# A change to a kernel

A Trainium2 kernel in raw Bass. Each change is traced through the code before it is run; then its result is given, and at the end why.

## The inputs

From the reference program:

~~~python
kernel_name = 'mk_gnn_preln_d1_gnn_r8_0468a0'
_drawn_inputs = setup_inputs
def setup_inputs(seed: int=0):
    np.random.seed(seed)
    _w = jnp.asarray
    def _rec_inputs():
        import jax
        import jax.numpy as jnp
        _gk = jax.random.key(seed)
        x = -0.0003713 + 1 * jax.random.normal(jax.random.fold_in(_gk, 1), (12500, 128), jnp.float32)
        _s = jax.random.randint(jax.random.fold_in(_gk, 2), (100000,), 0, 12500, jnp.int32)
        _d = jax.random.randint(jax.random.fold_in(_gk, 3), (100000,), 0, 12500, jnp.int32)
        _loop = jnp.arange(12500, dtype=jnp.int32)
        src = jnp.concatenate([_s, _d, _loop])
        dst = jnp.concatenate([_d, _s, _loop])
        _o = jnp.argsort(dst, stable=True)
        src = src[_o]
        dst = dst[_o]
        return (x, src, dst)
    x, src, dst = _rec_inputs()
    def _L0_gnn_setup():
        import jax, jax.numpy as jnp
        import numpy as np
        N = 12500
        E = 75000
        D_IN = 128
        D = 128
        L = 3
        def gru_cell(m, h, w_ih, w_hh, b_ih, b_hh):
            gi = m @ w_ih.T + b_ih
            gh = h @ w_hh.T + b_hh
            ir, iz, inn = jnp.split(gi, 3, axis=-1)
            hr, hz, hn = jnp.split(gh, 3, axis=-1)
            r = jax.nn.sigmoid(ir + hr)
            z = jax.nn.sigmoid(iz + hz)
            n = jnp.tanh(inn + r * hn)
            return (1.0 - z) * n + z * h
        key = jax.random.key(seed)
        ks = jax.random.split(key, 10)
        s = 1.0 / np.sqrt(D)
        x = jax.random.normal(ks[0], (N, D_IN), dtype=jnp.float32)
        edge_index = jax.random.randint(ks[1], (2, E), 0, N, dtype=jnp.int64)
        lin_w = jax.random.normal(ks[2], (D, D_IN), dtype=jnp.float32) * (1.0 / np.sqrt(D_IN))
        lin_b = jnp.zeros((D,), dtype=jnp.float32)
        weight = jax.random.normal(ks[3], (L, D, D), dtype=jnp.float32) * s
        w_ih = jax.random.normal(ks[4], (3 * D, D), dtype=jnp.float32) * s
        w_hh = jax.random.normal(ks[5], (3 * D, D), dtype=jnp.float32) * s
        b_ih = jnp.zeros((3 * D,), dtype=jnp.float32)
        b_hh = jnp.zeros((3 * D,), dtype=jnp.float32)
        return {'x': x, 'lin_w': lin_w, 'lin_b': lin_b, 'weight': weight, 'w_ih': w_ih, 'w_hh': w_hh, 'b_ih': b_ih, 'b_hh': b_hh, 'edge_index': edge_index}
    _L0_gnn_all = _L0_gnn_setup()
    _L0_gnn_in = {k: v for k, v in _L0_gnn_all.items() if k in ('lin_w', 'lin_b', 'weight', 'w_ih', 'w_hh', 'b_ih', 'b_hh')}
    del _L0_gnn_all
    return {'x': x, 'src': src, 'dst': dst, 'L0_gnn_lin_w': _L0_gnn_in['lin_w'], 'L0_gnn_lin_b': _L0_gnn_in['lin_b'], 'L0_gnn_weight': _L0_gnn_in['weight'], 'L0_gnn_w_ih': _L0_gnn_in['w_ih'], 'L0_gnn_w_hh': _L0_gnn_in['w_hh'], 'L0_gnn_b_ih': _L0_gnn_in['b_ih'], 'L0_gnn_b_hh': _L0_gnn_in['b_hh']}
def setup_inputs(seed=0):
    import zlib
    import numpy as np
    out = dict(_drawn_inputs(seed))
    spreads = {'L0_gnn_lin_b': (0.0, 0.1), 'L0_gnn_b_ih': (0.0, 0.1), 'L0_gnn_b_hh': (0.0, 0.1)}
    factors = {}
    for name, (base, spread) in spreads.items():
        noise = np.random.default_rng([zlib.crc32(name.encode()), seed]).standard_normal(out[name].shape)
        drawn = base * np.exp(spread * noise) if base else spread * noise
        out[name] = jnp.asarray(drawn.astype(out[name].dtype))
    for name, factor in factors.items():
        out[name] = (out[name] * factor).astype(out[name].dtype)
    return out
~~~

## The kernel

This version passes the check below. Lines that stand in the diff are not repeated here, as marked.

~~~python
from contextlib import ExitStack
import concourse.bass as bass
from concourse import mybir
# ... lines 4 to 16 stand in the diff
AX_X = mybir.AxisListType.X
F32 = mybir.dt.float32
I32 = mybir.dt.int32
RMAX = bass.bass_isa.ReduceOp.max
FAR = 1 << 20
PLAN_STEPS = 6
# ... lines 23 to 32 stand in the diff
        def sem(name):
            return ctx.enter_context(nc.semaphore(name))
        hT = sb("hT", [P, NPAD])
# ... lines 36 to 41 stand in the diff
        node_iota = sb("node_iota", [P, W])
        ident = sb("ident", [P, P])
        wih = sb("wih", [P, 3 * P])
        whh = sb("whh", [P, 3 * P])
        lin = sb("lin", [P, P])
        wmsg = sb("wmsg", [P, LAYERS * P])
        bias = sb("bias", [P, 3 + 3 + 1])
# ... lines 49 to 57 stand in the diff
        s_ext = sem("group_extremes_on_each_partition")
        s_allext = sem("group_extremes_over_all")
        s_plan = sem("plan_steps")
# ... lines 61 to 69 stand in the diff
        s_rstd = sem("rstd_ready")
        s_xn = sem("x_normed")
        s_xT = sem("x_transposed")
# ... lines 73 to 82 stand in the diff
        s_oh = sem("onehot_ready")
        s_sum = sem("group_summed")
        s_add = sem("group_added")
        s_xrel = sem("extra_destinations_shifted")
        s_xoh = sem("extra_onehot_ready")
        s_xsum = sem("extra_window_summed")
        s_xadd = sem("extra_window_added")
        s_gate = sem("gate_products")
        s_r = sem("r_ready")
        s_z = sem("z_ready")
        s_rh = sem("r_times_hn")
        s_npre = sem("n_preactivation")
        s_n = sem("n_ready")
        s_zero = sem("sums_cleared")
        s_blend = sem("blend_steps")
        s_h = sem("h_new_ready")
        s_m = sem("messages_ready")
        s_mc = sem("tile_left_psum")
        s_mst = sem("messages_stored")
# ... lines 102 to 133 stand in the diff
        xonehot = sb("xonehot", [P, GC, W])
        gr = sb("gr", [P, TN])
        gz = sb("gz", [P, TN])
        gn = sb("gn", [P, TN])
        npre = sb("npre", [P, TN])
        blend = sb("blend", [P, TN])
# ... lines 140 to 158 stand in the diff
            layer_program(LAYERS - 1, True)
# ... lines 160 to 196 stand in the diff
                                    pattern=[[-1, P]], channel_multiplier=1).then_inc(s_const, 1)
            nc.gpsimd.iota(iota_i[:], [[1, W]], base=0, channel_multiplier=0).then_inc(s_const, 1)
            nc.gpsimd.iota(group_i[:], [[1, NG]], base=1, channel_multiplier=0).then_inc(s_const, 1)
            nc.gpsimd.iota(tile_end_i[:], [[0, 1]], base=TN, channel_multiplier=TN).then_inc(s_const, 1)
# ... lines 201 to 221 stand in the diff
                with pool.Fori(0, STEPS) as i:
                    for h in range(IDX_HALVES):
                        pool.wait_ge(s_idx[h], 16 * (layer * STEPS + i + 1))
                        for r in range(RING):
                            g = layer * NG + (i * IDX_HALVES + h) * RING + r
                            pool.wait_ge(s_sum, g + 1 - RING + SUM_CREDIT)
                            pool.sem_inc(s_started, 1)
                            for c in range(GC):
                                k = r * GC + c
                                nc.gpsimd.indirect_dma_start(
                                    out=rows[:, r, c, :], out_offset=None, in_=messages[layer],
                                    in_offset=bass.IndirectOffsetOnAxis(ap=idx[:, h, k:k + 1], axis=0),
# ... lines 234 to 261 stand in the diff
                    t = layer * NT + tile
                    if last:
                        act.dma_start(blocks(xres[:]), tile_rows(x, tile * TN)).then_inc(s_xres, 16)
                    act.wait_ge(s_gate, 4 * t + 1)
                    nc.scalar.activation(gr[:], GATE_R, ACT.Sigmoid, bias=bias_rz[:, 0:1]).then_inc(s_r, 1)
                    act.wait_ge(s_npre, t + 1)
                    nc.scalar.activation(gn[:], npre[:], ACT.Tanh, bias=bias[:, 2:3]).then_inc(s_n, 1)
                    act.wait_ge(s_gate, 4 * t + 4)
                    nc.scalar.activation(gz[:], GATE_Z, ACT.Sigmoid, bias=bias_rz[:, 1:2]).then_inc(s_z, 1)
                    nc.scalar.copy(aggT[:, bass.ds(tile * TN, TN)], zeros[:]).then_inc(s_zero, 1)
                    if last:
                        act.wait_ge(s_mc, t + 1 + 1)
                        act.dma_start(tile_rows(out, tile * TN), blocks(mst[:])).then_inc(s_outst, 16)
                        act.wait_ge(s_outst, 16 * (tile + 1))
                    else:
                        act.wait_ge(s_h, t + 1)
                        nc.scalar.copy(hT[:, bass.ds(tile * TN, TN)], hnew[:])
                        act.wait_ge(s_m, t + 1)
                        nc.scalar.copy(mst[:], MSG).then_inc(s_mc, 1)
                        act.wait_ge(s_mc, t + 1 + 1)
                        act.dma_start(tile_rows(messages[layer + 1], tile * TN), blocks(mst[:])
                                      ).then_inc(s_mst, 16)
# ... lines 284 to 316 stand in the diff
                pe.wait_ge(s_add, groups_done + 1)
                for gate, bank, parts in ((0, GATE_R, "ih"), (2, GATE_HN, "h"), (2, GATE_IN, "i"), (1, GATE_Z, "ih")):
                    cols = slice(gate * P, (gate + 1) * P)
                    if "i" in parts:
                        mm = nc.tensor.matmul(bank, wih[:, cols], aggT[:, nodes], start=True, stop="h" not in parts)
                    if "h" in parts:
                        mm = nc.tensor.matmul(bank, whh[:, cols], hT[:, nodes], start="i" not in parts, stop=True)
                    mm.then_inc(s_gate, 1)
                pe.wait_ge(s_h, t + 1)
                pe.wait_ge(s_mc, t + 1)
                for b in range(TB):
                    cols = slice(b * P, (b + 1) * P)
                    if last:
                        mm = nc.tensor.transpose(MSG[:, cols], hnew[:, cols], ident[:])
                    else:
                        mm = nc.tensor.matmul(MSG[:, cols], hnew[:, cols], wmsg[:, bass.ds((layer + 1) * P, P)],
                                              start=True, stop=True)
                mm.then_inc(s_m, 1)
            extra = pe.alloc_register("extra_windows")
            pe.reg_mov(extra, 0)
            next_tile = pe.alloc_register("next_tile")
            def sum_group(layer, j, r):
                g = j * RING + r
                turn = layer * (NG // RING) + j
                pe.wait_ge(s_rows[r], 16 * GC * (turn + 1))
                windows = pe.value_load(plan[0:1, 1, bass.ds(g, 1)], min_val=1, max_val=NPAD // W)
                with pe.If(windows > 1):
                    with pe.Fori(1, windows):
                        pe.reg_add(extra, extra, 1)
                        pe.wait_ge(s_xoh, pe.snap(extra))
                        for c in range(GC):
                            mm = nc.tensor.matmul(XWINDOW, rows[:, r, c, :], xonehot[:, c, :],
                                                  start=(c == 0), stop=(c == GC - 1))
                        mm.then_inc(s_xsum, 1)
                pe.end_ifs()
                pe.wait_ge(s_oh, layer * NG + g + 1)
                for c in range(GC):
# ... lines 354 to 359 stand in the diff
                pe.reg_mov(next_tile, 0)
                with pe.Fori(0, NG // RING) as j:
                    for r in range(0, RING, 2):
                        sum_group(layer, j, r)
                        sum_group(layer, j, r + 1)
                        done = j * RING + r + 2
                        with pe.While(lambda: pe.value_load(
                                tile_ready[0:1, bass.ds(pe.snap(next_tile, min_val=0, max_val=NT), 1)]) <= done):
                            update_tile(layer, last, pe.snap(next_tile, min_val=0, max_val=NT - 1), layer * NG + done)
                            pe.reg_add(next_tile, next_tile, 1)
# ... lines 370 to 421 stand in the diff
            nc.vector.tensor_tensor(span[:], allext[0:1, 0, :], allext[0:1, 1, :], ALU.add).then_inc(s_plan, 1)
            dve.wait_ge(s_plan, 2)
            nc.vector.tensor_copy(plan[:, 0, :], lowest[0:1, :])
            nc.vector.tensor_copy(span_i[:], span[:]).then_inc(s_plan, 1)
            rel = edge_rel[:].rearrange("p (g c) -> p g c", c=GC)
            nc.vector.tensor_tensor(rel, rel, lowest[:].unsqueeze(2).to_broadcast([P, NG, GC]), ALU.subtract)
            nc.vector.scalar_tensor_tensor(needs[:], lowest[0:NT, :], tile_end[0:NT, 0:1], group_f[0:NT, :],
                                           ALU.is_lt, ALU.mult).then_inc(s_plan, 1)
            dve.wait_ge(s_plan, 4)
            nc.vector.tensor_scalar(windows_i[:], span_i[:], W.bit_length() - 1, None, ALU.logical_shift_right)
            nc.vector.tensor_reduce(needed[:], needs[:], AX_X, ALU.max).then_inc(s_plan, 1)
            dve.wait_ge(s_plan, 5)
            nc.vector.tensor_scalar(plan[:, 1, :], windows_i[:], 1, None, ALU.add).then_inc(s_plan, 1)
            nc.vector.tensor_copy(needed_i[:], needed[:]).then_inc(s_ready, 1)
# ... lines 436 to 444 stand in the diff
            dve.reg_mov(shifts, 0)
            next_tile = dve.alloc_register("next_tile")
            extra_low = dve.alloc_register("extra_window_low")
            columns = node_iota[:].unsqueeze(1).to_broadcast([P, GC, W])
            def window_onehot(out_, rel_):
                return nc.vector.tensor_tensor(out_, rel_.unsqueeze(2).to_broadcast([P, GC, W]), columns,
                                               ALU.is_equal)
            def make_onehot(layer, j, r):
                g = j * RING + r
                rel_g = edge_rel[:, bass.ds(g * GC, GC)]
                windows = dve.value_load(plan[0:1, 1, bass.ds(g, 1)], min_val=1, max_val=NPAD // W)
                with dve.If(windows > 1):
                    low = dve.value_load(plan[0:1, 0, bass.ds(g, 1)], min_val=0, max_val=NPAD - 1)
                    dve.reg_mov(extra_low, low)
                    dve.wait_ge(s_add, layer * NG + (j * RING + r - r % 2) + 1)
                    dve.reg_add(shifts, shifts, 1)
                    nc.vector.tensor_copy(xrel[:], rel_g).then_inc(s_xrel, 1)
                    with dve.Fori(1, windows):
                        dve.wait_ge(s_xrel, dve.snap(shifts))
                        dve.reg_add(shifts, shifts, 1)
                        nc.vector.tensor_scalar(xrel[:], xrel[:], -float(W), None, ALU.add).then_inc(s_xrel, 1)
                        dve.wait_ge(s_xrel, dve.snap(shifts))
                        window_onehot(xonehot[:], xrel[:]).then_inc(s_xoh, 1)
                        dve.reg_add(extra, extra, 1)
                        dve.wait_ge(s_xsum, dve.snap(extra))
                        dve.reg_add(extra_low, extra_low, W)
                        cols = aggT[:, bass.ds(dve.snap(extra_low, min_val=W, max_val=NPAD), W)]
                        nc.vector.tensor_tensor(cols, cols, XWINDOW, ALU.add).then_inc(s_xadd, 1)
                        dve.wait_ge(s_xadd, dve.snap(extra))
                dve.end_ifs()
                window_onehot(onehot[:, r % 2], rel_g).then_inc(s_oh, 1)
            def add_group(layer, j, r):
                g = j * RING + r
                low = dve.value_load(plan[0:1, 0, bass.ds(g, 1)], min_val=0, max_val=NPAD - 1)
                cols = aggT[:, bass.ds(low, W)]
                dve.wait_ge(s_sum, layer * NG + g + 1 + SUM_CREDIT)
                dve.wait_ge(s_add, layer * NG + g + 1)
                nc.vector.tensor_tensor(cols, cols, WINDOW[r % 2], ALU.add).then_inc(s_add, 1)
            def update_tile(layer, last, tile):
                t = layer * NT + tile
                nodes = bass.ds(tile * TN, TN)
                dve.wait_ge(s_gate, 4 * t + 2)
                dve.wait_ge(s_r, t + 1)
                nc.vector.scalar_tensor_tensor(blend[:], GATE_HN, bias[:, 5:6], gr[:], ALU.add, ALU.mult
                                               ).then_inc(s_rh, 1)
                dve.wait_ge(s_rh, t + 1)
                dve.wait_ge(s_gate, 4 * t + 3)
                nc.vector.tensor_tensor(npre[:], blend[:], GATE_IN, ALU.add).then_inc(s_npre, 1)
                dve.wait_ge(s_n, t + 1)
                nc.vector.tensor_tensor(blend[:], hT[:, nodes], gn[:], ALU.subtract).then_inc(s_blend, 1)
                dve.wait_ge(s_blend, 2 * t + 1)
                dve.wait_ge(s_z, t + 1)
                nc.vector.tensor_tensor(blend[:], blend[:], gz[:], ALU.mult).then_inc(s_blend, 1)
                dve.wait_ge(s_blend, 2 * t + 2)
                dve.wait_ge(s_mc, t + 1)
                nc.vector.tensor_tensor(hnew[:], blend[:], gn[:], ALU.add).then_inc(s_h, 1)
                dve.wait_ge(s_zero, t + 1)
                if last:
                    dve.wait_ge(s_m, t + 1)
                    dve.wait_ge(s_xres, 16 * (tile + 1))
                    nc.vector.tensor_tensor(mst[:], MSG, xres[:], ALU.add).then_inc(s_mc, 1)
            def layer_groups(layer, last):
                dve.reg_mov(next_tile, 0)
                with dve.Fori(0, NG // RING) as j:
                    for r in range(0, RING, 2):
                        make_onehot(layer, j, r)
                        make_onehot(layer, j, r + 1)
                        add_group(layer, j, r)
                        add_group(layer, j, r + 1)
                        done = j * RING + r + 2
                        with dve.While(lambda: dve.value_load(
                                tile_ready[0:1, bass.ds(dve.snap(next_tile, min_val=0, max_val=NT), 1)]) <= done):
                            update_tile(layer, last, dve.snap(next_tile, min_val=0, max_val=NT - 1))
                            dve.reg_add(next_tile, next_tile, 1)
            over_layers(dve, layer_groups)
def kernel(x, src, dst, L0_gnn_lin_w, L0_gnn_lin_b, L0_gnn_weight, L0_gnn_w_ih, L0_gnn_w_hh, L0_gnn_b_ih,
           L0_gnn_b_hh):
    import numpy as np
    import concourse.bacc as bacc
    from concourse.bass_utils import run_bass_kernel_spmd
# ... lines 525 to 531 stand in the diff
    edges = -(-E // unit) * unit
    def by_group(a, pad):
        whole = np.full(edges, pad, np.int32)
        whole[:E] = np.asarray(a)
        return np.ascontiguousarray(whole.reshape(edges // GE, P, GC).transpose(1, 0, 2).reshape(P, -1))
    def columns(b):
        return np.ascontiguousarray(np.asarray(b).reshape(-1, P).T)
# ... lines 539 to 545 stand in the diff
        "w_ihT": np.ascontiguousarray(np.asarray(L0_gnn_w_ih).T),
        "w_hhT": np.ascontiguousarray(np.asarray(L0_gnn_w_hh).T),
        "b_ih": columns(L0_gnn_b_ih),
        "b_hh": columns(L0_gnn_b_hh),
    }
# ... lines 551 to 558 stand in the diff
~~~

## The check

Each version is built for the chip and then run in the instruction-level simulator with its race detector on. The run must end, and the outputs must be finite and agree with the reference within bounds. A version can fail by a data race, a semaphore race, a deadlock, NaN or inf, wrong values, a read of memory that it has not written, or a refusal by the build. The simulator fills memory that was never written with NaN and refuses most reads of bytes that still belong to an earlier tile.

## Change 1, to the kernel above

~~~diff
--- before.py
+++ after.py
@@ -4,13 +4,15 @@
 P = 128
 LAYERS = 3
 EPS = 1e-5
-TN = 512
+TN = 256
 TB = TN // P
 GC = 8
 GE = GC * P
 W = 128
 RING = 4
 IDX_HALVES = 2
+PTN = 512
+PTB = PTN // P
 PRO = 5
 ALU = mybir.AluOpType
 ACT = mybir.ActivationFunctionType
@@ -23,10 +25,11 @@
 PLAN_STEPS = 6
 def gated_graph_layers(nc, x, src, dst, lin_wT, lin_b, weight, w_ihT, w_hhT, b_ih, b_hh, out, messages):
     NPAD = x.shape[0]
-    NT = NPAD // TN
+    NT = out.shape[0] // TN
+    PASSES = NPAD // (PTN * PRO)
     NG = src.shape[1] // GC
     STEPS = NG // (RING * IDX_HALVES)
-    assert NPAD % (TN * PRO) == 0 and NG % (RING * IDX_HALVES) == 0
+    assert NPAD % (PTN * PRO) == 0 and NG % (RING * IDX_HALVES) == 0 and out.shape[0] % TN == 0
     with ExitStack() as ctx:
         def sb(name, shape, dt=F32, scope=ctx):
             return scope.enter_context(nc.sbuf_tensor(name, shape, dt))
@@ -36,6 +39,8 @@
         aggT = sb("aggT", [P, NPAD + W])
         edge_src = sb("edge_src", [P, NG * GC], I32)
         edge_rel = sb("edge_rel", [P, NG * GC])
+        dst_i = sb("dst_i", [P, NG * GC], I32)
+        real_dst = dst_i[:].bitcast(F32)
         lowest = sb("lowest", [P, NG])
         plan = sb("plan", [1, 2, NG], I32)
         tile_ready = sb("tile_ready", [1, NT + 1], I32)
@@ -49,9 +54,25 @@
         bias_rz = sb("bias_rz", [P, 2])
         eps = sb("eps", [P, 1])
         zeros = sb("zeros", [P, TN])
-        psum = ctx.enter_context(nc.psum_tensor("psum", [P, 8, TN], F32))
+        idx = sb("idx", [P, IDX_HALVES, RING * GC], I32)
+        extremes = sb("extremes", [P, 2, NG])
+        allext = sb("allext", [P, 2, NG])
+        span = sb("span", [1, NG])
+        span_i = sb("span_i", [1, NG], I32)
+        windows_i = sb("windows_i", [1, NG], I32)
+        group_i = sb("group_i", [P, NG], I32)
+        group_f = sb("group_f", [P, NG])
+        tile_end_i = sb("tile_end_i", [P, 1], I32)
+        tile_end = sb("tile_end", [P, 1])
+        needs = sb("needs", [NT, NG])
+        needed = sb("needed", [NT, 1])
+        needed_i = sb("needed_i", [NT, 1], I32)
+        iota_i = sb("iota_i", [P, W], I32)
+        psum = ctx.enter_context(nc.psum_tensor("psum", [P, 8, PTN], F32))
         SUM_CREDIT = IDX_HALVES * RING
-        s_edges = sem("edges_loaded")
+        s_brz = sem("bias_rz_ready")
+        s_src = sem("src_loaded")
+        s_dstl = sem("dst_loaded")
         s_w = sem("weights_loaded")
         s_const = sem("constants_made")
         s_dst = sem("destination_steps")
@@ -61,9 +82,10 @@
         s_ready = sem("tile_ready_column")
         s_readyrow = sem("tile_ready_row")
         s_agg0 = sem("aggT_zero")
-        s_x = [sem(f"x_loaded_{s}") for s in range(PRO)]
+        s_xl = [sem(f"x_loaded_{i}") for i in range(PASSES)]
+        s_x = sem("x_passes_loaded")
+        s_seen = sem("statistics_seen")
         s_started = sem("groups_started")
-        s_seen = sem("statistics_seen")
         s_bn = sem("statistics_ready")
         s_var = sem("variance_ready")
         s_std = sem("std_ready")
@@ -73,10 +95,9 @@
         s_u = sem("relu_ready")
         s_lin = sem("linear_ready")
         s_h0 = sem("h0_ready")
-        s_h0T = sem("h0_in_hT")
         s_m0 = sem("first_messages_ready")
         s_m0c = sem("first_messages_copied")
-        s_m0free = sem("first_messages_free")
+        s_h0T = [sem(f"h0_in_hT_{s}") for s in range(PRO)]
         s_m0st = [sem(f"first_messages_stored_{s}") for s in range(PRO)]
         s_idx = [sem(f"indices_loaded_{h}") for h in range(IDX_HALVES)]
         s_rows = [sem(f"rows_gathered_{r}") for r in range(RING)]
@@ -102,32 +123,15 @@
         s_xres = sem("residual_loaded")
         s_outst = sem("out_stored")
         pro = ctx.enter_context(ExitStack())
-        xin = sb("xin", [P, PRO, TB, P], F32, pro)
-        stats = sb("stats", [P, PRO, TB, 6], F32, pro)
-        meanvar = sb("meanvar", [P, PRO, TB, 2], F32, pro)
-        std = sb("std", [P, PRO, TB], F32, pro)
-        rstd = sb("rstd", [P, PRO, TB], F32, pro)
-        u = sb("u", [P, PRO, TN], F32, pro)
-        h0 = sb("h0", [P, PRO, TN], F32, pro)
-        m0 = sb("m0", [P, PRO, TN], F32, pro)
-        allext = sb("allext", [P, 2, NG], F32, pro)
-        span = sb("span", [1, NG], F32, pro)
-        span_i = sb("span_i", [1, NG], I32, pro)
-        windows_i = sb("windows_i", [1, NG], I32, pro)
-        group_i = sb("group_i", [P, NG], I32, pro)
-        group_f = sb("group_f", [P, NG], F32, pro)
-        tile_end_i = sb("tile_end_i", [P, 1], I32, pro)
-        tile_end = sb("tile_end", [P, 1], F32, pro)
-        needs = sb("needs", [NT, NG], F32, pro)
-        needed = sb("needed", [NT, 1], F32, pro)
-        needed_i = sb("needed_i", [NT, 1], I32, pro)
-        iota_i = sb("iota_i", [P, W], I32, pro)
+        stats = sb("stats", [P, PRO, PTB, 6], F32, pro)
+        meanvar = sb("meanvar", [P, PRO, PTB, 2], F32, pro)
+        std = sb("std", [P, PRO, PTB], F32, pro)
+        rstd = sb("rstd", [P, PRO, PTB], F32, pro)
+        xn = sb("xn", [P, PRO, PTN], F32, pro)
+        u = sb("u", [P, PRO, PTN], F32, pro)
+        h0 = sb("h0", [P, PRO, PTN], F32, pro)
+        m0 = sb("m0", [P, PRO, PTN], F32, pro)
         pro.close()
-        assert 2 * NG * GC + 2 * NG <= NPAD
-        dst_i = aggT[:, 0:NG * GC].bitcast(I32)
-        negdst = aggT[:, NG * GC:2 * NG * GC]
-        extremes = aggT[:, 2 * NG * GC:2 * NG * GC + 2 * NG].rearrange("p (k g) -> p k g", k=2)
-        idx = sb("idx", [P, IDX_HALVES, RING * GC], I32)
         rows = sb("rows", [P, RING, GC, P])
         onehot = sb("onehot", [P, 2, GC, W])
         xrel = sb("xrel", [P, GC])
@@ -140,19 +144,29 @@
         hnew = sb("hnew", [P, TN])
         mst = sb("mst", [P, TN])
         xres = sb("xres", [P, TN])
-        GATE_R, GATE_HN, GATE_IN, GATE_Z = (psum[:, b, :] for b in range(4))
+        GATE_R, GATE_HN, GATE_IN, GATE_Z = (psum[:, b, 0:TN] for b in range(4))
         WINDOW = [psum[:, 4 + b, 0:W] for b in range(2)]
         XWINDOW = psum[:, 6, 0:W]
-        MSG = psum[:, 7, :]
-        def tile_rows(dram, row0):
-            return dram[bass.ds(row0, TN), :].rearrange("(b p) d -> p b d", p=P)
+        MSG = psum[:, 7, 0:TN]
+        def tile_rows(dram, row0, n=TN):
+            return dram[bass.ds(row0, n), :].rearrange("(b p) d -> p b d", p=P)
         def blocks(ap):
-            return ap.rearrange("p (b d) -> p b d", b=TB)
+            return ap.rearrange("p (b d) -> p b d", d=P)
         def staggered(*stages):
             for step in range(PRO + len(stages) - 1):
                 for k, stage in enumerate(stages):
                     if 0 <= step - k < PRO:
                         stage(step - k)
+        def over_passes(engine, one_pass):
+            one_pass(0)
+            with engine.Fori(1, PASSES) as i:
+                one_pass(i)
+        def later(i):
+            return not isinstance(i, int)
+        def prologue_scratch_free(engine):
+            for s in range(PRO):
+                engine.wait_ge(s_h0T[s], 16 * PASSES)
+                engine.wait_ge(s_m0st[s], 16 * PASSES)
         def over_layers(engine, layer_program):
             with engine.Fori(0, LAYERS - 1) as layer:
                 layer_program(layer, False)
@@ -160,37 +174,53 @@
         block = ctx.enter_context(nc.Block())
         @block.sync
         def _(sp):
-            sp.dma_start(edge_src[:], src).then_inc(s_edges, 16)
-            sp.dma_start(dst_i, dst).then_inc(s_edges, 16)
-            sp.dma_start(lin[:], lin_wT).then_inc(s_w, 16)
-            for i in range(LAYERS):
-                sp.dma_start(wmsg[:, i * P:(i + 1) * P], weight[i]).then_inc(s_w, 16)
-            sp.dma_start(wih[:], w_ihT).then_inc(s_w, 16)
-            sp.dma_start(whh[:], w_hhT).then_inc(s_w, 16)
-            sp.dma_start(bias[:, 0:3], b_ih).then_inc(s_w, 16)
-            sp.dma_start(bias[:, 3:6], b_hh).then_inc(s_w, 16)
-            sp.dma_start(bias[:, 6:7], lin_b).then_inc(s_w, 16)
-            with sp.Fori(0, NT // PRO) as i:
-                for s in range(PRO):
-                    sp.wait_ge(s_xT, i * PRO + s + 1)
-                    sp.dma_start(xin[:, s], tile_rows(x, (i * PRO + s) * TN)).then_inc(s_x[s], 16)
-            sp.wait_ge(s_ready, 1)
-            sp.dma_start(tile_ready[0:1, 0:NT], needed_i[:, :]).then_inc(s_readyrow, 16)
-            sp.wait_ge(s_readyrow, 16)
-            sp.wait_ge(s_h0T, NT + PRO)
-            for s in range(PRO):
-                sp.wait_ge(s_m0st[s], 16 * (NT // PRO))
-            with sp.Fori(0, LAYERS) as layer:
+            for i in range(PASSES):
+                sp.dma_start(blocks(hT[:, i * PRO * PTN:(i + 1) * PRO * PTN]), tile_rows(x, i * PRO * PTN, PRO * PTN)
+                             ).then_inc(s_xl[i], 16)
+                if i == 0:
+                    sp.dma_start(lin[:], lin_wT).then_inc(s_w, 16)
+                    sp.dma_start(bias[:, 6:7], lin_b).then_inc(s_w, 16)
+                    for k in range(LAYERS):
+                        sp.dma_start(wmsg[:, k * P:(k + 1) * P], weight[k]).then_inc(s_w, 16)
+                    sp.dma_start(wih[:], w_ihT).then_inc(s_w, 16)
+                    sp.dma_start(whh[:], w_hhT).then_inc(s_w, 16)
+                    sp.dma_start(bias[:, 0:3], b_ih).then_inc(s_w, 16)
+                    sp.dma_start(bias[:, 3:6], b_hh).then_inc(s_w, 16)
+            sp.dma_start(dst_i[:], dst).then_inc(s_dstl, 16)
+            sp.dma_start(edge_src[:], src).then_inc(s_src, 16)
+            for i in range(PASSES):
+                sp.wait_ge(s_xl[i], 16)
+                sp.sem_inc(s_x, 1)
+            def results_out(i):
+                def h0_out(s):
+                    t = i * PRO + s
+                    sp.wait_ge(s_h0, t + 1)
+                    sp.dma_start(hT[:, bass.ds(t * PTN, PTN)], h0[:, s, :]).then_inc(s_h0T[s], 16)
+                def m0_out(s):
+                    t = i * PRO + s
+                    sp.wait_ge(s_m0c, t + 1)
+                    sp.dma_start(tile_rows(messages[0], t * PTN, PTN), blocks(m0[:, s, :])).then_inc(s_m0st[s], 16)
+                staggered(h0_out, m0_out)
+            over_passes(sp, results_out)
+            def tile_ready_row():
+                sp.wait_ge(s_ready, 1)
+                sp.dma_start(tile_ready[0:1, 0:NT], needed_i[:, :]).then_inc(s_readyrow, 16)
+            sp.wait_ge(s_src, 16)
+            def indices(layer, i):
+                for h in range(IDX_HALVES):
+                    turn = i * IDX_HALVES + h
+                    sp.wait_ge(s_sum, layer * NG + (turn + 1 - IDX_HALVES) * RING + SUM_CREDIT)
+                    sp.dma_start(idx[:, h, :], edge_src[:, bass.ds(turn * RING * GC, RING * GC)]
+                                 ).then_inc(s_idx[h], 16)
+            indices(0, 0)
+            tile_ready_row()
+            with sp.Fori(1, STEPS) as i:
+                indices(0, i)
+            with sp.Fori(1, LAYERS) as layer:
                 with sp.Fori(0, STEPS) as i:
-                    for h in range(IDX_HALVES):
-                        turn = i * IDX_HALVES + h
-                        sp.wait_ge(s_sum, layer * NG + (turn + 1 - IDX_HALVES) * RING + SUM_CREDIT)
-                        sp.dma_start(idx[:, h, :], edge_src[:, bass.ds(turn * RING * GC, RING * GC)]
-                                     ).then_inc(s_idx[h], 16)
+                    indices(layer, i)
         @block.gpsimd
         def _(pool):
-            pool.sem_inc(s_h0T, PRO)
-            pool.sem_inc(s_m0free, 1)
             nc.gpsimd.memset(ident[:], 0.0).then_inc(s_const, 1)
             pool.wait_ge(s_const, 1)
             nc.gpsimd.affine_select(out=ident[:], in_=ident[:], compare_op=ALU.not_equal, fill=1.0, base=0,
@@ -201,21 +231,11 @@
             nc.gpsimd.memset(eps[:], EPS)
             nc.gpsimd.memset(zeros[:], 0.0).then_inc(s_const, 1)
             nc.gpsimd.memset(tile_ready[:], FAR).then_inc(s_const, 1)
+            nc.gpsimd.memset(aggT[:], 0.0).then_inc(s_agg0, 1)
             pool.wait_ge(s_ext, 2)
             nc.gpsimd.partition_all_reduce(allext[:].rearrange("p k g -> p (k g)"),
-                                           extremes.rearrange("p k g -> p (k g)"), P, RMAX).then_inc(s_allext, 1)
-            pool.wait_ge(s_allext, 1)
-            nc.gpsimd.memset(aggT[:], 0.0).then_inc(s_agg0, 1)
-            with pool.Fori(0, NT // PRO) as i:
-                for s in range(PRO):
-                    t = i * PRO + s
-                    pool.wait_ge(s_h0, t + 1 + 1)
-                    nc.gpsimd.tensor_copy(hT[:, bass.ds(t * TN, TN)], h0[:, s, :]).then_inc(s_h0T, 1)
-                    pool.wait_ge(s_m0c, t + 1 + 1)
-                    pool.dma_start(tile_rows(messages[0], t * TN), blocks(m0[:, s, :])).then_inc(s_m0st[s], 16)
-                for s in range(PRO):
-                    pool.wait_ge(s_m0st[s], 16 * (i + 1))
-                pool.sem_inc(s_m0free, 1)
+                                           extremes[:].rearrange("p k g -> p (k g)"), P, RMAX).then_inc(s_allext, 1)
+            prologue_scratch_free(pool)
             for layer in range(LAYERS):
                 if layer:
                     pool.wait_ge(s_mst, 16 * NT * layer)
@@ -234,28 +254,31 @@
                                 ).then_inc(s_rows[r], 16)
         @block.scalar
         def _(act):
-            act.sem_inc(s_u, 1)
-            act.sem_inc(s_h0, 1)
             act.sem_inc(s_mc, 1)
             act.wait_ge(s_const, 7)
             act.wait_ge(s_w, 16 * (6 + LAYERS))
-            with act.Fori(0, NT // PRO) as i:
-                def std_of(s):
-                    t = i * PRO + s
-                    act.wait_ge(s_var, t + 1)
-                    nc.scalar.activation(std[:, s, :], meanvar[:, s, :, 1], ACT.Sqrt, bias=eps[:, 0:1]
-                                         ).then_inc(s_std, 1)
+            def one_pass(i):
+                act.wait_ge(s_var, i + 1)
+                nc.scalar.activation(std[:], meanvar[:, :, :, 1], ACT.Sqrt, bias=eps[:, 0:1]).then_inc(s_std, 1)
                 def relu_of(s):
-                    t = i * PRO + s
-                    act.wait_ge(s_xT, t + 1 + PRO)
+                    act.wait_ge(s_xT, i * PRO + s + 1)
                     nc.scalar.activation(u[:, s, :], psum[:, s % 2, :], ACT.Relu).then_inc(s_u, 1)
                 def h0_of(s):
-                    t = i * PRO + s
-                    act.wait_ge(s_lin, t + 1)
-                    act.wait_ge(s_h0T, t + 1)
+                    act.wait_ge(s_lin, i * PRO + s + 1)
+                    if later(i):
+                        act.wait_ge(s_h0T[s], 16 * i)
                     nc.scalar.activation(h0[:, s, :], psum[:, 2 + s % 2, :], ACT.Identity, bias=bias[:, 6:7]
                                          ).then_inc(s_h0, 1)
-                staggered(std_of, relu_of, h0_of)
+                def m0_of(s):
+                    act.wait_ge(s_m0, i * PRO + s + 1)
+                    if later(i):
+                        act.wait_ge(s_m0st[s], 16 * i)
+                    nc.scalar.copy(m0[:, s, :], psum[:, 4 + s % 2, :]).then_inc(s_m0c, 1)
+                staggered(relu_of, h0_of, m0_of)
+            over_passes(act, one_pass)
+            act.wait_ge(s_brz, 1)
+            act.wait_ge(s_const, 7)
+            prologue_scratch_free(act)
             for layer in range(LAYERS):
                 last = layer == LAYERS - 1
                 with act.Fori(0, NT) as tile:
@@ -284,33 +307,36 @@
                         act.wait_ge(s_mst, 16 * (t + 1))
         @block.tensor
         def _(pe):
-            pe.sem_inc(s_xT, PRO)
             pe.sem_inc(s_sum, SUM_CREDIT)
             pe.wait_ge(s_w, 16 * (6 + LAYERS))
             pe.wait_ge(s_const, 2)
-            with pe.Fori(0, NT // PRO) as i:
+            def one_pass(i):
+                def bank_read(count, s):
+                    if s >= 2:
+                        pe.wait_ge(count, i * PRO + s - 1)
+                    elif later(i):
+                        pe.wait_ge(count, i * PRO + (s == 0) - (s == 1))
                 def transposes(s):
-                    t = i * PRO + s
-                    pe.wait_ge(s_xn, t + 1)
-                    pe.wait_ge(s_u, t + (s == 0))
-                    for b in range(TB):
-                        mm = nc.tensor.transpose(psum[:, s % 2, b * P:(b + 1) * P], xin[:, s, b, :], ident[:])
+                    pe.wait_ge(s_xn, i * PRO + s + 1)
+                    bank_read(s_u, s)
+                    for b in range(PTB):
+                        mm = nc.tensor.transpose(psum[:, s % 2, b * P:(b + 1) * P], xn[:, s, b * P:(b + 1) * P],
+                                                 ident[:])
                     mm.then_inc(s_xT, 1)
                 def linear(s):
-                    t = i * PRO + s
-                    pe.wait_ge(s_u, t + 1 + 1)
-                    pe.wait_ge(s_h0, t + (s == 0))
+                    pe.wait_ge(s_u, i * PRO + s + 1)
+                    bank_read(s_h0, s)
                     nc.tensor.matmul(psum[:, 2 + s % 2, :], lin[:], u[:, s, :], start=True, stop=True
                                      ).then_inc(s_lin, 1)
-                def messages(s):
-                    t = i * PRO + s
-                    pe.wait_ge(s_h0, t + 1 + 1)
-                    pe.wait_ge(s_m0c, t + (s == 0))
-                    for b in range(TB):
+                def messages_of(s):
+                    pe.wait_ge(s_h0, i * PRO + s + 1)
+                    bank_read(s_m0c, s)
+                    for b in range(PTB):
                         mm = nc.tensor.matmul(psum[:, 4 + s % 2, b * P:(b + 1) * P], h0[:, s, b * P:(b + 1) * P],
                                               wmsg[:, 0:P], start=True, stop=True)
                     mm.then_inc(s_m0, 1)
-                staggered(transposes, linear, messages)
+                staggered(transposes, linear, messages_of)
+            over_passes(pe, one_pass)
             def update_tile(layer, last, tile, groups_done):
                 t = layer * NT + tile
                 nodes = bass.ds(tile * TN, TN)
@@ -354,6 +380,8 @@
                     mm = nc.tensor.matmul(WINDOW[r % 2], rows[:, r, c, :], onehot[:, r % 2, c, :],
                                           start=(c == 0), stop=(c == GC - 1))
                 mm.then_inc(s_sum, 1)
+            pe.wait_ge(s_m0c, PRO * PASSES)
+            prologue_scratch_free(pe)
             pe.wait_ge(s_plan, PLAN_STEPS)
             pe.wait_ge(s_readyrow, 16)
             def layer_groups(layer, last):
@@ -370,52 +398,47 @@
             over_layers(pe, layer_groups)
         @block.vector
         def _(dve):
-            dve.sem_inc(s_m0c, 1)
             dve.sem_inc(s_add, 1)
-            dve.wait_ge(s_edges, 32)
-            nc.vector.tensor_copy(edge_rel[:], dst_i).then_inc(s_dst, 1)
+            def one_pass(i):
+                dve.wait_ge(s_x, i + 1)
+                x_pass = [hT[:, bass.ds((i * PRO + s) * PTN + b * P, P)] for s in range(PRO) for b in range(PTB)]
+                for k in range(PRO * PTB):
+                    st = nc.vector.bn_stats(stats[:, k // PTB, k % PTB, :], x_pass[k])
+                st.then_inc(s_bn, 1)
+                dve.wait_ge(s_bn, i + 1)
+                dve.sem_inc(s_seen, 1)
+                for k in range(PRO * PTB):
+                    ag = nc.vector.bn_aggr(meanvar[:, k // PTB, k % PTB, :], stats[:, k // PTB, k % PTB, :])
+                ag.then_inc(s_var, 1)
+                dve.wait_ge(s_std, i + 1)
+                nc.vector.reciprocal(rstd[:], std[:]).then_inc(s_rstd, 1)
+                dve.wait_ge(s_rstd, i + 1)
+                for s in range(PRO):
+                    if later(i):
+                        dve.wait_ge(s_xT, (i - 1) * PRO + s + 1)
+                    for b in range(PTB):
+                        norm = nc.vector.tensor_scalar(xn[:, s, b * P:(b + 1) * P], x_pass[s * PTB + b],
+                                                       meanvar[:, s, b, 0:1], rstd[:, s, b:b + 1],
+                                                       ALU.subtract, ALU.mult)
+                    norm.then_inc(s_xn, 1)
+            over_passes(dve, one_pass)
+            dve.wait_ge(s_dstl, 16)
+            nc.vector.tensor_copy(edge_rel[:], dst_i[:]).then_inc(s_dst, 1)
             dve.wait_ge(s_dst, 1)
-            nc.vector.tensor_scalar(negdst, edge_rel[:], 0.0, -float(FAR), ALU.is_lt, ALU.mult).then_inc(s_dst, 1)
-            nc.vector.tensor_reduce(extremes[:, 0, :], edge_rel[:].rearrange("p (g c) -> p g c", c=GC), AX_X, ALU.max
+            nc.vector.scalar_tensor_tensor(real_dst, edge_rel[:], float(FAR), edge_rel[:], ALU.is_lt, ALU.mult
+                                           ).then_inc(s_dst, 1)
+            nc.vector.tensor_reduce(lowest[:], edge_rel[:].rearrange("p (g c) -> p g c", c=GC), AX_X, ALU.min
+                                    ).then_inc(s_dst, 1)
+            dve.wait_ge(s_dst, 3)
+            nc.vector.tensor_reduce(extremes[:, 0, :], real_dst.rearrange("p (g c) -> p g c", c=GC), AX_X, ALU.max
                                     ).then_inc(s_ext, 1)
-            dve.wait_ge(s_dst, 2)
-            nc.vector.tensor_tensor(negdst, negdst, edge_rel[:], ALU.subtract).then_inc(s_dst, 1)
-            dve.wait_ge(s_dst, 3)
-            nc.vector.tensor_reduce(extremes[:, 1, :], negdst.rearrange("p (g c) -> p g c", c=GC), AX_X, ALU.max
-                                    ).then_inc(s_ext, 1)
+            nc.vector.tensor_scalar(extremes[:, 1, :], lowest[:], -1.0, None, ALU.mult).then_inc(s_ext, 1)
             dve.wait_ge(s_w, 16 * (6 + LAYERS))
-            nc.vector.tensor_tensor(bias_rz[:], bias[:, 0:2], bias[:, 3:5], ALU.add)
+            nc.vector.tensor_tensor(bias_rz[:], bias[:, 0:2], bias[:, 3:5], ALU.add).then_inc(s_brz, 1)
             dve.wait_ge(s_const, 7)
             nc.vector.tensor_copy(node_iota[:], iota_i[:])
             nc.vector.tensor_copy(group_f[:], group_i[:])
             nc.vector.tensor_copy(tile_end[:], tile_end_i[:]).then_inc(s_dst, 1)
-            with dve.Fori(0, NT // PRO) as i:
-                def statistics(s):
-                    t = i * PRO + s
-                    dve.wait_ge(s_x[s], 16 * (i + 1))
-                    for b in range(TB):
-                        st = nc.vector.bn_stats(stats[:, s, b, :], xin[:, s, b, :])
-                    st.then_inc(s_bn, 1)
-                    dve.wait_ge(s_bn, t + 1)
-                    dve.sem_inc(s_seen, 1)
-                    for b in range(TB):
-                        ag = nc.vector.bn_aggr(meanvar[:, s, b, :], stats[:, s, b, :])
-                    ag.then_inc(s_var, 1)
-                def normed(s):
-                    t = i * PRO + s
-                    dve.wait_ge(s_std, t + 1)
-                    nc.vector.reciprocal(rstd[:, s, :], std[:, s, :]).then_inc(s_rstd, 1)
-                    dve.wait_ge(s_rstd, t + 1)
-                    for b in range(TB):
-                        xn = nc.vector.tensor_scalar(xin[:, s, b, :], xin[:, s, b, :], meanvar[:, s, b, 0:1],
-                                                     rstd[:, s, b:b + 1], ALU.subtract, ALU.mult)
-                    xn.then_inc(s_xn, 1)
-                def messages_out(s):
-                    t = i * PRO + s
-                    dve.wait_ge(s_m0, t + 1)
-                    dve.wait_ge(s_m0free, i + 1)
-                    nc.vector.tensor_copy(m0[:, s, :], psum[:, 4 + s % 2, :]).then_inc(s_m0c, 1)
-                staggered(statistics, normed, lambda s: None, messages_out)
             dve.wait_ge(s_allext, 1)
             dve.wait_ge(s_dst, 4)
             nc.vector.tensor_scalar(lowest[:], allext[:, 1, :], -1.0, None, ALU.mult).then_inc(s_plan, 1)
@@ -436,9 +459,7 @@
             dve.wait_ge(s_plan, PLAN_STEPS)
             dve.wait_ge(s_readyrow, 16)
             dve.wait_ge(s_agg0, 1)
-            dve.wait_ge(s_h0T, NT + PRO)
-            for s in range(PRO):
-                dve.wait_ge(s_m0st[s], 16 * (NT // PRO))
+            prologue_scratch_free(dve)
             extra = dve.alloc_register("extra_windows")
             shifts = dve.alloc_register("extra_shifts")
             dve.reg_mov(extra, 0)
@@ -525,7 +546,8 @@
     x = np.asarray(x)
     N, D = x.shape
     E = src.shape[0]
-    whole = -(-N // (TN * PRO)) * TN * PRO
+    whole = -(-N // (PTN * PRO)) * PTN * PRO
+    tiles = -(-N // TN) * TN
     x_rows = np.zeros((whole, D), x.dtype)
     x_rows[:N] = x
     unit = GE * RING * IDX_HALVES
@@ -539,7 +561,7 @@
     arrays = {
         "x": x_rows,
         "src": by_group(src, 0),
-        "dst": by_group(dst, -1),
+        "dst": by_group(dst, FAR),
         "lin_wT": np.ascontiguousarray(np.asarray(L0_gnn_lin_w).T),
         "lin_b": columns(L0_gnn_lin_b),
         "weight": np.ascontiguousarray(L0_gnn_weight),
@@ -551,8 +573,8 @@
     nc = bacc.Bacc("TRN2", target_bir_lowering=False, num_devices=1)
     args = {n: nc.dram_tensor(f"in_{n}", a.shape, mybir.dt.from_np(a.dtype), kind="ExternalInput").ap()
             for n, a in arrays.items()}
-    args["messages"] = [nc.dram_tensor(f"messages_{i}", (whole, D), F32, kind="Internal").ap() for i in range(LAYERS)]
-    args["out"] = nc.dram_tensor("out_rows", (whole, D), F32, kind="ExternalOutput").ap()
+    args["messages"] = [nc.dram_tensor(f"messages_{i}", (tiles if i else whole, D), F32, kind="Internal").ap() for i in range(LAYERS)]
+    args["out"] = nc.dram_tensor("out_rows", (tiles, D), F32, kind="ExternalOutput").ap()
     gated_graph_layers(nc, **args)
     r = run_bass_kernel_spmd(nc, [{f"in_{n}": a for n, a in arrays.items()}], core_ids=[0])
     return r.results[0]["out_rows"][:N]
~~~

### Trace

1. Diff inventory, in order.
 - Constants: TN 512→256, new PTN=512, PTB=4. `NT = out.shape[0] // TN`, `PASSES = NPAD // (PTN * PRO)`.
 - SBUF: dst_i, extremes, idx and the planning tiles become permanent. zeros and the tile buffers halve. The psum tensor is [P, 8, PTN].
 - Semaphores: s_edges splits into s_src and s_dstl. New s_brz, s_xl[i] and single s_x. s_h0T is per slot. s_m0free goes.
 - Scratch under `pro`: xn replaces xin.
 - Helpers: blocks by d=P, over_passes, later, prologue_scratch_free.
 - sync: x goes straight into hT; h0 and m0 leave from this queue; indices are split.
 - gpsimd: loses the h0 copy, the m0 store and two initial increments.
 - scalar: loses `act.sem_inc(s_u, 1)` and `act.sem_inc(s_h0, 1)`, gains m0_of.
 - tensor: loses the s_xT credit, gains bank_read.
 - vector: loses the s_m0c credit; one pass at a time; padding FAR in place of -1.
 - Host: `tiles`, shapes of messages and out.

2. Numbers. N=12500, so whole = 5·2560 = 12800 and PASSES = 5. tiles = 49·256 = 12544, NT = 49. E = 212500 pads to 212992, so NG = 208, STEPS = 26, NG·GC = 1664. The assert holds: 12800 % 2560 = 0, 208 % 8 = 0, 12544 % 256 = 0.

3. Does SBUF still fit? hT is 51200 B and aggT 51712 B. The three edge arrays take 19968 B, other constants near 10 KB, and the planning tiles with idx near 9 KB. The pro scratch is 4·10240+800 = 41760 B, larger than the 36896 B of loop buffers that reuse it. The total is near 184 KB, against about 208 KiB usable by the Trainium skill's SBUF page. Space closes, and PSUM is 8 banks of 2 KiB as before.

4. Who fills x before the statistics read it? sync issues `blocks(hT[:, i * PRO * PTN:...])` with 20 blocks of 128, then `sp.wait_ge(s_xl[i], 16)` and `sp.sem_inc(s_x, 1)`. Vector waits `dve.wait_ge(s_x, i + 1)`. Each load has its own semaphore, so no wait can be met by another load's engines. Block s·4+b matches `x_pass[s * PTB + b]`. This closes.

5. Can the h0 store into hT overtake the norm's read of x? `h0_out(s)` waits `s_h0 >= t + 1`. That needs s_lin, then s_u, then s_xT, then `s_xn >= t + 1`, whose increment sits on the last norm of slot s. Only tile t's 512 columns are written. Ordered.

6. Pass 0 by hand. Vector: bn_stats raises s_bn to 1, bn_aggr raises s_var to 1. Scalar waits `s_var >= 1` and raises s_std to 1. Reciprocal raises s_rstd to 1, and the norms raise s_xn to 5 in the end. With i the int 0, `later(i)` is false.
 Tensor, transposes: s=0 and s=1 take no bank wait; s=2 waits s_u ≥ 1, s=3 waits ≥ 2, s=4 waits ≥ 3. Bank 0 serves s=0, 2, 4, so s=2 needs relu 0 finished, a count of 1. That agrees.
 linear and messages_of follow the same rule on s_h0 and s_m0c, with banks 2–3 and 4–5. The pass ends with s_xT = s_u = s_lin = s_h0 = s_m0 = s_m0c = 5.

7. Is anything racing between passes 0 and 1 on vector and scalar? Vector reaches bn_aggr of pass 1 after waiting s_std ≥ 1, so scalar's read of meanvar is over. Scalar rewrites std only after s_var ≥ 2, and vector raises that after having waited s_rstd ≥ 1. In pass 1 the norm into xn slot s waits `(i - 1) * PRO + s + 1` = s+1 on s_xT, so transpose s of pass 0 has read it. No hole appears.

8. Pass 1, i a loop register from `engine.Fori(1, PASSES)`, so `later(i)` is true. Tensor runs `transposes(0)`: `s_xn >= 6` is met by vector's pass 1. Then `bank_read(s_u, 0)` takes the branch `pe.wait_ge(count, i * PRO + (s == 0) - (s == 1))`. What count does it want? (s == 0) is 1 and (s == 1) is 0, so the target is 5 + 1 = 6.
 For s=1 the target is 5 − 1 = 4: bank 1 was last read for s=3 of pass 0, the fourth relu. That one is right. For s=0, bank 0 was last read for s=4, the fifth relu, so a count of 5 would mean the bank is free. The line asks one more.

9. Is there a credit that makes 6 reachable? The older form `pe.wait_ge(s_u, t + (s == 0))` ran with `act.sem_inc(s_u, 1)`, which this diff removes. The initial increments that remain are s_mc on scalar, s_sum on tensor and s_add on vector; none touches s_u. The sole other source of s_u is `relu_of`, `.then_inc(s_u, 1)`, five times per pass. So s_u stands at 5 once pass 0 ends.

10. Who can give the sixth? Scalar's relu_of(0) in pass 1, behind `act.wait_ge(s_xT, i * PRO + s + 1)`, that is s_xT ≥ 6. s_xT stands at 5, and its sixth increment rides on the last transpose of `transposes(0)` in pass 1, the very instructions behind tensor's wait. Tensor waits for scalar and scalar for tensor. No earlier wait in the pass depends on timing, so every schedule arrives here. Vector would finish pass 1's norms and stop in pass 2 at s_xT ≥ 6; sync would stop in h0_out(0) at s_h0 ≥ 6.
 The same expression stands behind linear(0) on s_h0 and messages_of(0) on s_m0c, each with the same excess, though neither is reached.

11. Remaining places, briefly. The scratch overlay: rows and onehot cover xn, u and h0, and all four consumers call prologue_scratch_free, with 16·5 = 80 on each of ten semaphores; m0st implies the reads up the chain. The padding FAR = 2^20 is exact in fp32, and the `is_lt` product makes padded edges 0 for the maximum. The gather's index DMA waits s_src. `pe.wait_ge(s_m0c, PRO * PASSES)` is 25, reachable in count. None of these lies before the stop.

12. Weighing. Pass 0 orders its accesses, space fits, and the operands used before the stop are of ordinary kinds. The wait in step 8 is unsatisfiable on every schedule, at the first transpose of the second pass. The forecast is a deadlock between the tensor and scalar engines in the prologue.

Verdict before the run: it deadlocks (chance of passing: 3 in 100).

### Result

The version deadlocked.

~~~text
DeadlockException: Deadlock detected!
simulate(): machine quiescent with 16 timeline(s) still parked — deadlock:
  Core 0: ACT waits for PE, PE waits for ACT.
  The program has branches, so an instruction said to be still to come may never run.
  Core 0: ACT is stuck at I-1099 (Activation, kernel.py:265): x_transposed (Sem125) is 5 and must be >= 6. PE I-1386 (Matmult, kernel.py:323) would add 1, but comes 3 instructions after I-1383, where PE is stuck; 4 more instructions would add to it.
  Core 0: PE is stuck at I-1383 (Matmult, kernel.py:323): relu_ready (Sem126) is 5 and must be >= 6. ACT I-1099 (Activation, kernel.py:265) would add 1, but AC
~~~

## Trying a fix

Steps 8 to 10 found it. PE at kernel.py:323 needs relu_ready (Sem126) at 6, but it stands at 5; ACT at kernel.py:265 needs x_transposed (Sem125) at 6, also at 5. The excess is `(s == 0)` in `bank_read`, so mending the helper covers all three counts. The last line is cut.

~~~diff
--- before.py
+++ after.py
@@ -316,5 +316,5 @@
                         pe.wait_ge(count, i * PRO + s - 1)
                     elif later(i):
-                        pe.wait_ge(count, i * PRO + (s == 0) - (s == 1))
+                        pe.wait_ge(count, i * PRO - (s == 1))
                 def transposes(s):
                     pe.wait_ge(s_xn, i * PRO + s + 1)
~~~

Slot 0 now waits for 5·i reads, the last use of its even bank, and slot 1 for 5·i − 1, the last use of its odd bank. All are supplied by the previous pass, for `s_u`, `s_h0` and `s_m0c` alike. No count or space total changes. The remaining risk is a fault in later passes, the planning or the layer loops, which the stop hid; their printed waits and scratch reuse appear ordered, so passing is likely. Chance of passing: 86 in 100.

The patched version passed the check.

The run confirms that the prologue and the loops behind it end with values in bounds in the simulator; the patched version was not run on a chip. The patch cures the fault: the wait stays and its target is the bank's last reader. It gives up no overlap and no part of the change.

## Why change 1 failed

The rule is arithmetic from the code: a count that only the waiter's own successor can bring about never arrives. Before the change each of the three counts started at one, by `act.sem_inc(s_u, 1)`, `act.sem_inc(s_h0, 1)` and `dve.sem_inc(s_m0c, 1)`, and that credit matched the `(s == 0)` in the targets. A chip would hang as well, since its engines wait on the same semaphores; the Trainium skill's page on debugging hangs names unsatisfiable waits as a cause (not run).

The trace in hindsight. The forecast was right. Step 8 decided it with the target, and steps 9 and 10 showed that no credit remains and that the missing increment lies behind the wait. One side remark in step 10 is false: vector would not stop in pass 2 at `s_xT >= 6`. It stops earlier in that pass, at `dve.wait_ge(s_std, i + 1)` with a target of 3, because scalar is stuck in `relu_of(0)` of pass 1 with s_std at 2. The verdict does not rest on that remark. Step 1 also lists idx among the tiles that become permanent; it was already allocated in the outer scope, and the diff only moves its allocation ahead of the prologue scratch. The space sum of step 3 rests partly on rounded sizes, but the version was built and simulated. The pass of the patched version supports the closings in steps 4, 5, 7 and 11 in the simulator.

To carry over. When a change removes or alters a semaphore's starting credit, recompute every wait target on that semaphore, at the first trip of the second pass above all, and ask who can give the last increment it needs.
